# A change to a kernel

A Trainium2 kernel in raw Bass. Each change is traced through the code before it is run; then its result is given, and at the end why.

## The inputs

The reference program's inputs, by name, type and shape:

~~~text
L0_attn_x: float32 [4, 1024, 128]
L0_attn_W_in: float32 [384, 128]
L0_attn_W_out: float32 [128, 192]
L0_attn_conv_w: float32 [192, 1, 3]
L0_attn_conv_b: float32 [192]
L0_attn_dt_w: float32 [192, 192]
L0_attn_dt_b: float32 [192]
L0_attn_A: float32 [192]
L0_attn_Dp: float32 [192]
L0_ffn_gate_w: float32 [8, 128]
L0_ffn_w1: float32 [8, 128, 128]
L0_ffn_b1: float32 [8, 128]
L0_ffn_w2: float32 [8, 128, 128]
L0_ffn_b2: float32 [8, 128]
L0_ffn_w3: float32 [8, 128, 128]
L0_ffn_b3: float32 [8, 128]
L0_ffn_sw1: float32 [128, 128]
L0_ffn_sb1: float32 [128]
L0_ffn_sw2: float32 [128, 128]
L0_ffn_sb2: float32 [128]
L0_ffn_sw3: float32 [128, 128]
L0_ffn_sb3: float32 [128]
~~~

## The kernel

This version passes the check below.

~~~python
from contextlib import ExitStack
import numpy as np
import concourse.bass as bass
from concourse import mybir
ALU = mybir.AluOpType
ACT = mybir.ActivationFunctionType
F32 = mybir.dt.float32
F32R = mybir.dt.float32r
P = 128
T = 512
NCH = T // P
EPS = 1e-5
W0, W1, W2, CB, DTB, AC, DP = range(7)
def build(nc, x, xT, w_in, w_out, w_dt, chan, gate, w1, w3, w2, b1, b3, b2, sb2, out):
    tokens = x.shape[0]
    NB = tokens // T
    DI = w_out.shape[0]
    CR = DI - P
    NE = gate.shape[1]
    NX = NE + 1
    LAST = NB - 1
    rows = (P, CR)
    x_chunks = x.rearrange("(b c p) d -> b p c d", c=NCH, p=P)
    out_chunks = out.rearrange("(b c p) d -> b p c d", c=NCH, p=P)
    with ExitStack() as ctx:
        def sb(name, shape, dt=F32):
            return ctx.enter_context(nc.sbuf_tensor(name, shape, dt))
        def bank(name):
            return ctx.enter_context(nc.psum_tensor(name, [P, T], F32))
        def sem(name):
            return ctx.enter_context(nc.semaphore(name))
        win_raw = sb("win_raw", [P, 2 * DI])
        win_h, win_l = sb("win_h", [P, 2 * DI], F32R), sb("win_l", [P, 2 * DI], F32R)
        wdt_raw = sb("wdt_raw", [P, 2, 2 * P])
        wdt_h, wdt_l = sb("wdt_h", [P, 2, 2 * P], F32R), sb("wdt_l", [P, 2, 2 * P], F32R)
        wout = sb("wout", [P, 2, P])
        cv = sb("cv", [P, 2, 7])
        wgate = sb("wgate", [P, NE])
        w13_raw = sb("w13_raw", [P, 2, NX, P])
        w13_h, w13_l = sb("w13_h", [P, 2, NX, P], F32R), sb("w13_l", [P, 2, NX, P], F32R)
        w2_sb = sb("w2_sb", [P, NX, P])
        b13 = sb("b13", [P, 2, NX])
        b2_raw = sb("b2_raw", [P, P])
        b2_h, b2_l = sb("b2_h", [P, P], F32R), sb("b2_l", [P, P], F32R)
        ident = sb("ident", [P, P])
        pick_raw = sb("pick_raw", [P, NE, P])
        pick = sb("pick", [P, NE, P], F32R)
        zeros = sb("zeros", [P, T])
        group_keep = sb("group_keep", [P, NCH * NE])
        minus_half = sb("minus_half", [P, NCH])
        xw = sb("xw", [P, 2, T + 2])
        xh, xl = sb("xh", [P, 2, T + 2], F32R), sb("xl", [P, 2, T + 2], F32R)
        craw = sb("craw", [P, 2, T + 2])
        tap = sb("tap", [P, 2, T])
        conv = sb("conv", [P, 2, T])
        xconv = sb("xconv", [P, 2, 2, T])
        sz = sb("sz", [P, 2, 2, T])
        xc_h = sb("xc_h", [P, 2, 2, T], F32R)
        xc_l = sb("xc_l", [P, 2, T], F32R)
        mag = sb("mag", [P, 2, T])
        pos = sb("pos", [P, 2, T])
        dt = sb("dt", [P, 2, 2, T])
        ae = sb("ae", [P, 2, 2, T])
        x_tm = sb("x_tm", [P, 2, NCH, P])
        csum = sb("csum", [P, 2, 2, T])
        y = sb("y", [P, 2, T])
        r = sb("r", [P, NCH, P])
        stats = sb("stats", [P, NCH, 6])
        mv = sb("mv", [P, NCH, 2])
        ve = sb("ve", [P, NCH])
        rstd = sb("rstd", [P, NCH])
        x1T = sb("x1T", [P, 2, T])
        x1h, x1l = sb("x1h", [P, 2, T], F32R), sb("x1l", [P, 2, T], F32R)
        lg = sb("lg", [P, NCH, NE])
        top = sb("top", [P, NCH, 8])
        shifted = sb("shifted", [P, NCH, NE])
        ex = sb("ex", [P, NCH, NE])
        above, level, order, wanted = (sb(n, [P, NCH, NE]) for n in ("above", "level", "order", "wanted"))
        n_above = sb("n_above", [P, NCH])
        den, rden = sb("den", [P, NCH]), sb("rden", [P, NCH])
        comb = sb("comb", [P, NCH, P])
        cT = sb("cT", [P, 2, T], F32R)
        s_act = sb("s_act", [P, 2, T])
        hu = sb("hu", [P, 2, T])
        h = sb("h", [P, 3, T])
        fin = sb("fin", [P, T])
        stats2 = sb("stats2", [P, NCH, 6])
        mv2 = sb("mv2", [P, NCH, 2])
        ve2 = sb("ve2", [P, NCH])
        rstd2 = sb("rstd2", [P, NCH])
        neg_mean = sb("neg_mean", [P, NCH])
        shift2 = sb("shift2", [P, NCH])
        o_tm = sb("o_tm", [P, 2, NCH, P])
        bG, bU, bC, bY, m0, m1, m2, m3 = (bank(n) for n in ("bG", "bU", "bC", "bY", "m0", "m1", "m2", "m3"))
        ld_win, ld_small, ld_wdt, ld_wout, ld_w13, ld_w2, ld_b2 = (
            sem(n) for n in ("ld_win", "ld_small", "ld_wdt", "ld_wout", "ld_w13", "ld_w2", "ld_b2"))
        z_window, z_pool, z_dve = sem("z_window"), sem("z_pool"), sem("z_dve")
        c_ident, c_pickraw = sem("c_ident"), sem("c_pickraw")
        c_winh, c_winl, c_wdth, c_wdtl, c_w13h, c_w13l, c_pick, c_b2h, c_b2l = (
            sem(n) for n in ("c_winh", "c_winl", "c_wdth", "c_wdtl", "c_w13h", "c_w13l", "c_pick", "c_b2h", "c_b2l"))
        xw_in = [sem("xw_in0"), sem("xw_in1")]
        x_in = [sem("x_in0"), sem("x_in1")]
        o_out = [sem("o_out0"), sem("o_out1")]
        (f_xh, f_xl, f_proj, f_raw, f_cv, f_sx, f_lowA, f_lowC, f_B, f_szC, f_szA, f_dtm, f_v, f_e, f_L, f_dt,
         f_ae) = (
            sem(n) for n in ("f_xh", "f_xl", "f_proj", "f_raw", "f_cv", "f_sx", "f_lowA", "f_lowC", "f_B", "f_szC",
                             "f_szA", "f_dtm", "f_v", "f_e", "f_L", "f_dt", "f_ae"))
        (s_wd, s_g, s_cs, s_y1, s_y2, s_y, s_op, s_r, s_bn, s_mv, s_ve, s_rs, s_x1, s_xt, s_x1h, s_x1l, s_lg,
         s_l, s_d, s_ex, s_gate, s_cc, s_ct, s_cT) = (
            sem(n) for n in ("s_wd", "s_g", "s_cs", "s_y1", "s_y2", "s_y", "s_op", "s_r", "s_bn", "s_mv", "s_ve",
                             "s_rs", "s_x1", "s_xt", "s_x1h", "s_x1l", "s_lg", "s_l", "s_d", "s_ex", "s_gate",
                             "s_cc", "s_ct", "s_cT"))
        (e_g, e_u, e_cb, e_s, e_hu, e_h, e_y, e_yd, e_f, n_t, n_bn, n_mv, n_ve, n_rs, n_sh, n_o) = (
            sem(n) for n in ("e_g", "e_u", "e_cb", "e_s", "e_hu", "e_h", "e_y", "e_yd", "e_f", "n_t", "n_bn",
                             "n_mv", "n_ve", "n_rs", "n_sh", "n_o"))
        def wait(eng, s, v):
            if not (isinstance(v, int) and v <= 0):
                eng.wait_ge(s, v)
        block = ctx.enter_context(nc.Block())
        @block.sync
        def _(sp):
            sp.dma_start(win_raw[:], w_in).then_inc(ld_win, 16)
            def load_window(j):
                p = j % 2
                wait(sp, f_xl, j - 1)
                if j == 0 or j == 1:
                    sp.wait_ge(z_window, 1)
                if p == 0:
                    dst, src = xw[:, p, 1:T + 2], xT[:, j * T:(j + 1) * T + 1]
                else:
                    dst, src = xw[:, p, 0:T + 1], xT[:, j * T - 1:(j + 1) * T]
                sp.dma_start(dst, src).then_inc(xw_in[p], 16)
            load_window(0)
            sp.dma_start(cv[:, 0, :], chan[0:P, :]).then_inc(ld_small, 16)
            sp.dma_start(cv[0:CR, 1, :], chan[P:DI, :]).then_inc(ld_small, 16)
            sp.dma_start(b13[:, 0, :], b1).then_inc(ld_small, 16)
            sp.dma_start(b13[:, 1, :], b3).then_inc(ld_small, 16)
            sp.wait_ge(z_dve, 1)
            sp.dma_start(wdt_raw[:, 0, 0:DI], w_dt[0:P, :]).then_inc(ld_wdt, 16)
            sp.dma_start(wdt_raw[0:CR, 1, 0:DI], w_dt[P:DI, :]).then_inc(ld_wdt, 16)
            sp.dma_start(wdt_raw[CR:2 * CR, 1, 0:DI], w_dt[P:DI, :]).then_inc(ld_wdt, 16)
            sp.dma_start(wout[:, 0, :], w_out[0:P, :]).then_inc(ld_wout, 16)
            sp.dma_start(wout[0:CR, 1, :], w_out[P:DI, :]).then_inc(ld_wout, 16)
            sp.dma_start(wgate[:], gate).then_inc(ld_wout, 16)
            load_window(1)
            for j in range(2):
                sp.dma_start(x_tm[:, j], x_chunks[j]).then_inc(x_in[j], 16)
            sp.dma_start(w13_raw[:, 0], w1).then_inc(ld_w13, 16)
            sp.dma_start(w13_raw[:, 1], w3).then_inc(ld_w13, 16)
            sp.dma_start(w2_sb[:], w2).then_inc(ld_w2, 16)
            sp.wait_ge(z_pool, 1)
            sp.dma_start(b2_raw[0:NE, :], b2).then_inc(ld_b2, 16)
            sp.dma_start(b2_raw[NE:2 * NE, :], b2).then_inc(ld_b2, 16)
            sp.dma_start(b2_raw[2 * NE:2 * NE + 1, :], sb2).then_inc(ld_b2, 16)
            for s in range(NB + 3):
                j = s + 2
                if j < NB:
                    load_window(j)
                j = s + 1
                if 2 <= j < NB:
                    wait(sp, s_r, j - 1)
                    sp.dma_start(x_tm[:, j % 2], x_chunks[j]).then_inc(x_in[j % 2], 16)
                j = s - 3
                if j >= 0:
                    sp.wait_ge(n_o, j + 1)
                    sp.dma_start(out_chunks[j], o_tm[:, j % 2]).then_inc(o_out[j % 2], 16)
            for p in range(2):
                sp.wait_ge(o_out[p], 16 * NB // 2)
        @block.tensor
        def _(pe):
            def mm3(dst, wh, wl, mh, ml, start=True, stop=True):
                pe.matmul(dst, wh, mh, start=start, stop=False)
                pe.matmul(dst, wh, ml, start=False, stop=False)
                return pe.matmul(dst, wl, mh, start=False, stop=stop)
            def f_project(j):
                p = j % 2
                if j == 0:
                    pe.wait_ge(c_winl, 1)
                pe.wait_ge(f_xl, j + 1)
                for t, dst in ((0, m0), (1, m1)):
                    wait(pe, f_v, 2 * (j - 1) + t + 1)
                    c = slice(t * P, (t + 1) * P)
                    mm3(dst[:], win_h[:, c], win_l[:, c], xh[:, p, 1:T + 1], xl[:, p, 1:T + 1]).then_inc(f_proj, 1)
                wait(pe, f_szA, j)
                for t in range(2):
                    c = slice(t * P, (t + 1) * P)
                    last = mm3(m2[:, 2 * t:2 * t + 2], win_h[:, c], win_l[:, c],
                               xh[:, p, 0:T + 2:T + 1], xl[:, p, 0:T + 2:T + 1])
                last.then_inc(f_proj, 1)
            def f_project_z(j):
                p = j % 2
                wait(pe, s_l, j)
                pe.wait_ge(f_raw, 2 * j + 2)
                c = slice(2 * P, 3 * P)
                mm3(m2[:], win_h[:, c], win_l[:, c], xh[:, p, 1:T + 1], xl[:, p, 1:T + 1]).then_inc(f_B, 1)
            def f_dt_product(j):
                p = j % 2
                if j == 0:
                    pe.wait_ge(c_wdtl, 1)
                pe.wait_ge(f_sx, 2 * j + 2)
                pe.wait_ge(f_lowA, j + 1)
                pe.wait_ge(f_lowC, j + 1)
                pe.wait_ge(f_szC, j + 1)
                for t, dst in ((0, m0), (1, m1)):
                    c = slice(t * P, (t + 1) * P)
                    mm3(dst[:], wdt_h[:, 0, c], wdt_l[:, 0, c], xc_h[:, p, 0], xc_l[:, p], stop=False)
                    pe.matmul(dst[:], wdt_h[:, 1, c], xc_h[:, p, 1], start=False, stop=False)
                    pe.matmul(dst[:], wdt_l[:, 1, c], xc_h[:, p, 1], start=False, stop=True).then_inc(f_dtm, 1)
            def s_project(j):
                pe.wait_ge(s_y, 2 * j + 2)
                pe.wait_ge(f_raw, min(2 * (j + 2), 2 * NB))
                if j == 0:
                    pe.wait_ge(ld_wout, 48)
                for c in range(NCH):
                    k = slice(c * P, (c + 1) * P)
                    pe.matmul(m2[:, k], y[:, 0, k], wout[:, 0, :], start=True, stop=False)
                    last = pe.matmul(m2[:, k], y[:, 1, k], wout[:, 1, :], start=False, stop=True)
                last.then_inc(s_op, 1)
            def s_turn(j):
                pe.wait_ge(s_x1, j + 1)
                wait(pe, n_o, j - 1)
                for c in range(NCH):
                    k = slice(c * P, (c + 1) * P)
                    last = pe.transpose(m3[:, k], r[:, c, :], ident[:])
                last.then_inc(s_xt, 1)
            def s_route(j):
                p = j % 2
                pe.wait_ge(s_x1h, j + 1)
                pe.wait_ge(s_r, j + 1)
                for c in range(NCH):
                    last = pe.matmul(m2[:, c * NE:(c + 1) * NE], x1T[:, p, c * P:(c + 1) * P], wgate[:],
                                     start=True, stop=True)
                last.then_inc(s_lg, 1)
            def s_turn_weights(j):
                pe.wait_ge(s_cc, j + 1)
                for c in range(NCH):
                    k = slice(c * P, (c + 1) * P)
                    last = pe.transpose(m3[:, k], comb[:, c, :], ident[:])
                last.then_inc(s_ct, 1)
            def e_up(j, k):
                p = j % 2
                e = (k - 1) % NX
                if j == 0 and k == 0:
                    pe.wait_ge(c_w13l, 1)
                if k == 0:
                    pe.wait_ge(s_x1l, j + 1)
                wait(pe, e_s, NX * j + k)
                mm3(bG[:], w13_h[:, 0, e], w13_l[:, 0, e], x1h[:, p], x1l[:, p]).then_inc(e_g, 1)
                wait(pe, e_hu, NX * j + k)
                mm3(bU[:], w13_h[:, 1, e], w13_l[:, 1, e], x1h[:, p], x1l[:, p]).then_inc(e_u, 1)
            def e_spread(j, k):
                e = (k - 1) % NX
                if k == 1:
                    pe.wait_ge(s_cT, j + 1)
                    if j == 0:
                        pe.wait_ge(c_pick, 1)
                wait(pe, e_h, NE * j + k - 1)
                pe.matmul(bC[:], pick[:, e], cT[:, j % 2], start=True, stop=True).then_inc(e_cb, 1)
            def e_down(j, k):
                e = (k - 1) % NX
                if k == 0:
                    pe.wait_ge(e_hu, NX * j + 1)
                    wait(pe, e_f, j)
                    if j == 0:
                        pe.wait_ge(ld_w2, 16)
                else:
                    pe.wait_ge(e_h, NE * j + k)
                pe.matmul(bY[:], w2_sb[:, e], h[:, k % 3], start=(k == 0), stop=False).then_inc(e_y, 1)
            def e_bias(j):
                p = j % 2
                if j == 0:
                    pe.wait_ge(c_b2l, 1)
                pe.matmul(bY[:], b2_h[:], cT[:, p], start=False, stop=False)
                pe.matmul(bY[:], b2_l[:], cT[:, p], start=False, stop=True).then_inc(e_yd, 1)
            def n_turn(j):
                pe.wait_ge(e_f, j + 1)
                pe.wait_ge(s_cT, min(j + 2, NB))
                for c in range(NCH):
                    k = slice(c * P, (c + 1) * P)
                    last = pe.transpose(m3[:, k], fin[:, k], ident[:])
                last.then_inc(n_t, 1)
            pe.wait_ge(c_ident, 1)
            for s in range(NB + 3):
                F, S, E, N = s < NB, 1 <= s <= NB, 2 <= s <= NB + 1, s >= 3
                for k in range(NX):
                    if E:
                        e_up(s - 2, k)
                        if k >= 2:
                            e_down(s - 2, k - 2)
                            e_spread(s - 2, k - 1)
                    if k == 0 and N:
                        n_turn(s - 3)
                    if k == 1 and F:
                        f_project(s)
                    if k == 2 and S:
                        s_project(s - 1)
                    if k == 4 and S:
                        s_turn(s - 1)
                    if k == 4 and F:
                        f_dt_product(s)
                    if k == 5 and S:
                        s_route(s - 1)
                    if k == 6 and F:
                        f_project_z(s)
                if E:
                    e_spread(s - 2, 8)
                    e_down(s - 2, 7)
                if S:
                    s_turn_weights(s - 1)
                if E:
                    e_down(s - 2, 8)
                    e_bias(s - 2)
        @block.scalar
        def _(act):
            def split_window(j):
                p = j % 2
                act.wait_ge(xw_in[p], 16 * (j // 2 + 1))
                wait(act, f_B, j - 1)
                act.activation(xh[:, p], xw[:, p], ACT.Copy).then_inc(f_xh, 1)
            def f_taps(j):
                p = j % 2
                if j == 0:
                    act.wait_ge(ld_small, 4 * 16)
                act.wait_ge(f_proj, 3 * j + 3)
                wait(act, f_cv, 4 * j)
                for t, src in ((0, m0), (1, m1)):
                    n = rows[t]
                    act.activation(craw[0:n, t, 1:T + 1], src[0:n, :], ACT.Copy)
                    act.activation(craw[0:n, t, 0:T + 2:T + 1], m2[0:n, 2 * t:2 * t + 2], ACT.Copy)
                    act.activation(tap[0:n, t], src[0:n, :], ACT.Identity, scale=cv[0:n, t, W1:W1 + 1],
                                   bias=cv[0:n, t, CB:CB + 1]).then_inc(f_raw, 1)
                wait(act, s_y, 2 * (j - 1))
                act.activation(sz[0:CR, p, 1], m1[CR:2 * CR, :], ACT.Silu).then_inc(f_szC, 1)
            def f_silu(j):
                p = j % 2
                wait(act, f_dtm, 2 * (j - 1))
                for t in range(2):
                    n = rows[t]
                    act.wait_ge(f_cv, 4 * j + 3 + t)
                    act.activation(xconv[0:n, p, t], conv[0:n, t], ACT.Silu)
                    act.activation(xc_h[0:n, p, t], conv[0:n, t], ACT.Silu).then_inc(f_sx, 1)
            def f_silu_z(j):
                act.wait_ge(f_B, j + 1)
                act.activation(sz[:, j % 2, 0], m2[:], ACT.Silu).then_inc(f_szA, 1)
            def f_parts(j):
                for t, src in ((0, m0), (1, m1)):
                    n, bias = rows[t], cv[0:rows[t], t, DTB:DTB + 1]
                    act.wait_ge(f_dtm, 2 * j + t + 1)
                    wait(act, f_dt, 2 * (j - 1) + t + 1)
                    act.activation(mag[0:n, t], src[0:n, :], ACT.Abs, bias=bias)
                    act.activation(pos[0:n, t], src[0:n, :], ACT.Relu, bias=bias).then_inc(f_v, 1)
            def f_softplus(j):
                p = j % 2
                for t in range(2):
                    n = rows[t]
                    act.wait_ge(f_v, 2 * j + t + 1)
                    act.activation(mag[0:n, t], mag[0:n, t], ACT.Exp, scale=-1.0).then_inc(f_e, 1)
                for t in range(2):
                    n = rows[t]
                    act.wait_ge(f_e, 2 * j + t + 1)
                    act.activation(mag[0:n, t], mag[0:n, t], ACT.Ln, bias=1.0).then_inc(f_L, 1)
            def f_decay(j):
                p = j % 2
                for t in range(2):
                    n = rows[t]
                    act.wait_ge(f_dt, 2 * j + t + 1)
                    act.activation(ae[0:n, p, t], dt[0:n, p, t], ACT.Exp,
                                   scale=cv[0:n, t, AC:AC + 1]).then_inc(f_ae, 1)
            def s_exp(j):
                act.wait_ge(s_d, j + 1)
                act.activation(ex[:], shifted[:], ACT.Exp).then_inc(s_ex, 1)
            def n_norm(j):
                p = j % 2
                act.wait_ge(n_sh, j + 1)
                wait(act, o_out[p], 16 * (j // 2))
                for c in range(NCH):
                    last = act.activation(o_tm[:, p, c], m3[:, c * P:(c + 1) * P], ACT.Identity,
                                          scale=rstd2[:, c:c + 1], bias=shift2[:, c:c + 1])
                last.then_inc(n_o, 1)
            def s_copy(j):
                p = j % 2
                act.wait_ge(s_xt, j + 1)
                wait(act, e_f, j - 1)
                act.activation(x1T[:, p], m3[:], ACT.Copy)
                act.activation(x1h[:, p], m3[:], ACT.Copy).then_inc(s_x1h, 1)
            def s_copy_weights(j):
                p = j % 2
                act.wait_ge(s_ct, j + 1)
                wait(act, e_yd, j - 1)
                act.activation(cT[:, p], m3[:], ACT.Copy).then_inc(s_cT, 1)
            def e_silu(j, k):
                e = (k - 1) % NX
                act.wait_ge(e_g, NX * j + k + 1)
                wait(act, e_hu, NX * j + k - 1)
                act.activation(s_act[:, k % 2], bG[:], ACT.Silu, bias=b13[:, 0, e:e + 1]).then_inc(e_s, 1)
            act.wait_ge(ld_win, 16)
            act.activation(win_h[:], win_raw[:], ACT.Copy).then_inc(c_winh, 1)
            split_window(0)
            for s in range(NB + 3):
                F, S, E, N = s < NB, 1 <= s <= NB, 2 <= s <= NB + 1, s >= 3
                for k in range(NX):
                    if E:
                        e_silu(s - 2, k)
                    if k == 1 and F:
                        f_taps(s)
                    if k == 1 and N:
                        n_norm(s - 3)
                    if k == 2 and F:
                        f_silu(s)
                    if k == 4 and S:
                        s_copy(s - 1)
                    if k == 5 and F:
                        f_parts(s)
                    if k == 5 and (F or S):
                        act.preload_act_table_set("natural_log_exp_and_others")
                        if F:
                            f_softplus(s)
                        if S:
                            s_exp(s - 1)
                        if F:
                            f_decay(s)
                    if k == 6 and F:
                        f_silu_z(s)
                    if k == 7 and s + 1 < NB:
                        split_window(s + 1)
                    if s == 0 and k == 3:
                        act.wait_ge(ld_wdt, 48)
                        act.activation(wdt_h[:], wdt_raw[:], ACT.Copy).then_inc(c_wdth, 1)
                if S:
                    s_copy_weights(s - 1)
                if s == 0:
                    act.wait_ge(ld_w13, 32)
                    act.activation(w13_h[:].rearrange("p a e d -> p (a e d)"),
                                   w13_raw[:].rearrange("p a e d -> p (a e d)"), ACT.Copy).then_inc(c_w13h, 1)
                    act.wait_ge(c_pickraw, 2)
                    act.activation(pick[:].rearrange("p e d -> p (e d)"),
                                   pick_raw[:].rearrange("p e d -> p (e d)"), ACT.Copy).then_inc(c_pick, 1)
                    act.wait_ge(ld_b2, 48)
                    act.activation(b2_h[:], b2_raw[:], ACT.Copy).then_inc(c_b2h, 1)
        @block.vector
        def _(dve):
            gates = [0]
            def f_conv(j):
                wait(dve, f_sx, 2 * j)
                for t in range(2):
                    n = rows[t]
                    dve.wait_ge(f_raw, 2 * j + t + 1)
                    wait(dve, f_cv, 4 * j)
                    dve.scalar_tensor_tensor(out=conv[0:n, t], in0=craw[0:n, t, 0:T], scalar=cv[0:n, t, W0:W0 + 1],
                                             in1=tap[0:n, t], op0=ALU.mult, op1=ALU.add).then_inc(f_cv, 1)
                for t in range(2):
                    n = rows[t]
                    dve.wait_ge(f_cv, 4 * j + t + 1)
                    dve.scalar_tensor_tensor(out=conv[0:n, t], in0=craw[0:n, t, 2:T + 2],
                                             scalar=cv[0:n, t, W2:W2 + 1], in1=conv[0:n, t],
                                             op0=ALU.mult, op1=ALU.add).then_inc(f_cv, 1)
            def f_low(j):
                p = j % 2
                dve.wait_ge(f_sx, 2 * j + 2)
                wait(dve, f_dtm, 2 * (j - 1))
                dve.tensor_tensor(xc_h[CR:2 * CR, p, 1], xconv[0:CR, p, 1], xc_h[0:CR, p, 1].bitcast(F32),
                                  ALU.subtract).then_inc(f_lowC, 1)
            def f_soft(j):
                p = j % 2
                for t in range(2):
                    n = rows[t]
                    dve.wait_ge(f_L, 2 * j + t + 1)
                    wait(dve, s_g, 2 * (j - 2) + t + 1)
                    dve.tensor_tensor(dt[0:n, p, t], pos[0:n, t], mag[0:n, t], ALU.add).then_inc(f_dt, 1)
            def s_sum(j, t):
                p, n = j % 2, rows[t]
                dve.wait_ge(s_g, 2 * j + t + 1)
                wait(dve, s_cs, 2 * (j - 1) + t + 1)
                first = 0.0 if p == 0 else csum[0:n, 1 - p, t, T - 1:T]
                dve.tensor_tensor_scan(csum[0:n, p, t], dt[0:n, p, t], zeros[0:n], first,
                                       ALU.add, ALU.add).then_inc(s_cs, 1)
                dve.wait_ge(s_cs, 2 * j + t + 1)
                dve.tensor_tensor(ae[0:n, p, t], csum[0:n, p, t], ae[0:n, p, t], ALU.mult).then_inc(s_y1, 1)
                dve.wait_ge(s_y1, 2 * j + t + 1)
                dve.scalar_tensor_tensor(out=ae[0:n, p, t], in0=xconv[0:n, p, t], scalar=cv[0:n, t, DP:DP + 1],
                                         in1=ae[0:n, p, t], op0=ALU.mult, op1=ALU.add).then_inc(s_y2, 1)
            def s_stats(j):
                p = j % 2
                dve.wait_ge(s_op, j + 1)
                dve.wait_ge(x_in[p], 16 * (j // 2 + 1))
                wait(dve, s_xt, j)
                flat = r[:].rearrange("p c d -> p (c d)")
                dve.tensor_tensor(flat, m2[:], x_tm[:, p].rearrange("p c d -> p (c d)"), ALU.add).then_inc(s_r, 1)
                dve.wait_ge(s_r, j + 1)
                for c in range(NCH):
                    last = dve.bn_stats(stats[:, c], r[:, c])
                last.then_inc(s_bn, 1)
                dve.wait_ge(s_bn, j + 1)
                for c in range(NCH):
                    last = dve.bn_aggr(mv[:, c], stats[:, c])
                last.then_inc(s_mv, 1)
            def s_norm(j):
                dve.wait_ge(s_rs, j + 1)
                for c in range(NCH):
                    last = dve.tensor_scalar(r[:, c], r[:, c], mv[:, c, 0:1], rstd[:, c:c + 1],
                                             ALU.subtract, ALU.mult)
                last.then_inc(s_x1, 1)
            flat = lambda t: t[:].rearrange("p c e -> p (c e)")
            def step(ins):
                gates[0] += 1
                ins.then_inc(s_gate, 1)
                dve.wait_ge(s_gate, gates[0])
            def s_gating(j):
                dve.wait_ge(s_lg, j + 1)
                dve.tensor_copy(flat(lg), m2[:, 0:NCH * NE]).then_inc(s_l, 1)
                dve.wait_ge(s_l, j + 1)
                for c in range(NCH):
                    last = dve.max(top[:, c], lg[:, c])
                step(last)
                best = top[:, :, 0:1].broadcast_to([P, NCH, NE])
                second = top[:, :, 1:2].broadcast_to([P, NCH, NE])
                dve.tensor_tensor(shifted[:], lg[:], best, ALU.subtract).then_inc(s_d, 1)
                dve.tensor_tensor(above[:], lg[:], second, ALU.is_gt)
                dve.tensor_tensor(n_above[:], top[:, :, 0], top[:, :, 1], ALU.is_gt)
                step(dve.tensor_tensor(level[:], lg[:], second, ALU.is_equal))
                step(dve.tensor_tensor_scan(flat(order), group_keep[:], flat(level), 0.0, ALU.mult, ALU.add))
                step(dve.tensor_tensor(order[:], order[:], n_above[:].unsqueeze(2).broadcast_to([P, NCH, NE]), ALU.add))
                step(dve.scalar_tensor_tensor(out=flat(wanted), in0=flat(order), scalar=2.0, in1=flat(level),
                                              op0=ALU.is_le, op1=ALU.mult))
                step(dve.tensor_tensor(wanted[:], wanted[:], above[:], ALU.add))
            def s_gating_end(j):
                dve.wait_ge(s_ex, j + 1)
                dve.tensor_tensor(wanted[:], wanted[:], ex[:], ALU.mult)
                step(dve.tensor_reduce(den[:], ex[:], mybir.AxisListType.X, ALU.add))
                step(dve.reciprocal(rden[:], den[:]))
                step(dve.tensor_tensor(wanted[:], wanted[:], rden[:].unsqueeze(2).broadcast_to([P, NCH, NE]), ALU.mult))
                wait(dve, s_ct, j)
                step(dve.tensor_copy(comb[:, :, 0:NE].bitcast(F32R), wanted[:]))
                dve.tensor_tensor(comb[:, :, NE:2 * NE].bitcast(F32R), wanted[:], comb[:, :, 0:NE],
                                  ALU.subtract).then_inc(s_cc, 1)
            def e_gate(j, k):
                e = (k - 1) % NX
                dve.wait_ge(e_s, NX * j + k + 1)
                dve.wait_ge(e_u, NX * j + k + 1)
                if k == 0:
                    wait(dve, e_y, NX * j - 2)
                else:
                    wait(dve, e_h, NE * j + k - 2)
                dve.scalar_tensor_tensor(out=h[:, 0] if k == 0 else hu[:, k % 2], in0=bU[:],
                                         scalar=b13[:, 1, e:e + 1], in1=s_act[:, k % 2],
                                         op0=ALU.add, op1=ALU.mult).then_inc(e_hu, 1)
            def e_weigh(j, k):
                dve.wait_ge(e_hu, NX * j + k + 1)
                dve.wait_ge(e_cb, NE * j + k)
                wait(dve, e_y, NX * j + k - 2)
                dve.tensor_tensor(h[:, k % 3], hu[:, k % 2], bC[:], ALU.mult).then_inc(e_h, 1)
            def e_sum(j):
                dve.wait_ge(e_yd, j + 1)
                wait(dve, n_t, j)
                dve.tensor_tensor(fin[:], bY[:], x1T[:, j % 2], ALU.add).then_inc(e_f, 1)
            def n_stats(j):
                dve.wait_ge(n_t, j + 1)
                for c in range(NCH):
                    last = dve.bn_stats(stats2[:, c], m3[:, c * P:(c + 1) * P])
                last.then_inc(n_bn, 1)
                dve.wait_ge(n_bn, j + 1)
                for c in range(NCH):
                    last = dve.bn_aggr(mv2[:, c], stats2[:, c])
                last.then_inc(n_mv, 1)
            dve.memset(wdt_raw[:], 0.0)
            dve.memset(wout[:], 0.0).then_inc(z_dve, 1)
            dve.memset(y[CR:P, 1], 0.0)
            dve.memset(zeros[:], 0.0)
            dve.memset(comb[:], 0.0)
            dve.memset(group_keep[:], 1.0).then_inc(z_dve, 1)
            dve.wait_ge(z_dve, 2)
            dve.memset(group_keep[:, 0:NCH * NE:NE], 0.0)
            dve.memset(comb[:, :, 2 * NE:2 * NE + 1], 1.0).then_inc(z_dve, 1)
            dve.wait_ge(c_winh, 1)
            dve.tensor_tensor(win_l[:], win_raw[:], win_h[:].bitcast(F32), ALU.subtract).then_inc(c_winl, 1)
            dve.wait_ge(ld_small, 4 * 16)
            dve.wait_ge(z_dve, 3)
            for s in range(NB + 3):
                F, S, E, N = s < NB, 1 <= s <= NB, 2 <= s <= NB + 1, s >= 3
                if N:
                    e_sum(s - 3)
                for k in range(NX):
                    if E:
                        e_gate(s - 2, k)
                        if k >= 2:
                            e_weigh(s - 2, k - 1)
                    if k == 0 and S:
                        s_sum(s - 1, 0)
                    if k == 0 and N:
                        n_stats(s - 3)
                    if k == 1 and S:
                        s_sum(s - 1, 1)
                    if k == 1 and F:
                        f_conv(s)
                    if k == 2 and F:
                        f_low(s)
                    if k == 3 and S:
                        s_stats(s - 1)
                        s_norm(s - 1)
                    if k == 5 and S:
                        s_gating(s - 1)
                    if k == 5 and F:
                        f_soft(s)
                    if k == 6 and S:
                        s_gating_end(s - 1)
                    if s == 0 and k == 3:
                        dve.wait_ge(c_wdth, 1)
                        dve.tensor_tensor(wdt_l[:], wdt_raw[:], wdt_h[:].bitcast(F32), ALU.subtract).then_inc(c_wdtl, 1)
                if E:
                    e_weigh(s - 2, NE)
        @block.gpsimd
        def _(pool):
            def split_low(j):
                p = j % 2
                pool.wait_ge(f_xh, j + 1)
                wait(pool, f_B, j - 1)
                pool.tensor_tensor(xl[:, p], xw[:, p], xh[:, p].bitcast(F32), ALU.subtract).then_inc(f_xl, 1)
            def f_low(j):
                p = j % 2
                pool.wait_ge(f_sx, 2 * j + 1)
                wait(pool, f_dtm, 2 * j)
                pool.tensor_tensor(xc_l[:, p], xconv[:, p, 0], xc_h[:, p, 0].bitcast(F32),
                                   ALU.subtract).then_inc(f_lowA, 1)
            def s_weigh(j, t):
                p, n = j % 2, rows[t]
                pool.wait_ge(f_ae, 2 * j + t + 1)
                pool.tensor_tensor(dt[0:n, p, t], dt[0:n, p, t], xconv[0:n, p, t], ALU.mult).then_inc(s_wd, 1)
                pool.wait_ge(s_wd, 2 * j + t + 1)
                pool.tensor_tensor(dt[0:n, p, t], dt[0:n, p, t], ae[0:n, p, t], ALU.mult).then_inc(s_g, 1)
            def s_z(j, t):
                p, n = j % 2, rows[t]
                pool.wait_ge(s_y2, 2 * j + t + 1)
                wait(pool, s_op, j)
                if j == 0:
                    pool.wait_ge(z_dve, 2)
                pool.tensor_tensor(y[0:n, t], ae[0:n, p, t], sz[0:n, p, t], ALU.mult).then_inc(s_y, 1)
            def inv_std(j, have, mean_var, shifted_var, eps_done, count, result, done):
                pool.wait_ge(have, j + 1)
                pool.tensor_scalar(shifted_var[:], mean_var[:, :, 1], EPS, 1.0, ALU.add, ALU.mult).then_inc(eps_done, 1)
                pool.wait_ge(eps_done, count)
                pool.tensor_tensor(result[:], shifted_var[:], minus_half[:], ALU.pow).then_inc(done, 1)
            def n_shift(j):
                pool.tensor_scalar(neg_mean[:], mv2[:, :, 0], -1.0, 1.0, ALU.mult, ALU.mult).then_inc(n_ve, 1)
                pool.wait_ge(n_ve, 2 * j + 2)
                pool.wait_ge(n_rs, j + 1)
                pool.tensor_tensor(shift2[:], neg_mean[:], rstd2[:], ALU.mult).then_inc(n_sh, 1)
            def s_low(j):
                p = j % 2
                pool.wait_ge(s_x1h, j + 1)
                wait(pool, e_yd, j - 1)
                pool.tensor_tensor(x1l[:, p], x1T[:, p], x1h[:, p].bitcast(F32), ALU.subtract).then_inc(s_x1l, 1)
            pool.memset(xw[:, :, 0:T + 2:T + 1], 0.0).then_inc(z_window, 1)
            pool.memset(ident[:], 0.0)
            pool.memset(pick_raw[:], 0.0)
            pool.memset(b2_raw[:], 0.0)
            pool.memset(minus_half[:], -0.5).then_inc(z_pool, 1)
            pool.wait_ge(z_pool, 1)
            pool.affine_select(out=ident[:], in_=ident[:], compare_op=ALU.not_equal, fill=1.0, base=0,
                               pattern=[[-1, P]], channel_multiplier=1).then_inc(c_ident, 1)
            pool.affine_select(out=pick_raw[:], in_=pick_raw[:], compare_op=ALU.not_equal, fill=1.0, base=0,
                               pattern=[[-1, NE], [0, P]], channel_multiplier=1).then_inc(c_pickraw, 1)
            pool.wait_ge(c_pickraw, 1)
            pool.affine_select(out=pick_raw[:], in_=pick_raw[:], compare_op=ALU.not_equal, fill=1.0, base=-NE,
                               pattern=[[-1, NE], [0, P]], channel_multiplier=1).then_inc(c_pickraw, 1)
            split_low(0)
            for s in range(NB + 3):
                F, S, E, N = s < NB, 1 <= s <= NB, 2 <= s <= NB + 1, s >= 3
                if S:
                    s_z(s - 1, 0)
                if N:
                    inv_std(s - 3, n_mv, mv2, ve2, n_ve, 2 * (s - 3) + 1, rstd2, n_rs)
                    n_shift(s - 3)
                if S:
                    s_z(s - 1, 1)
                if F:
                    f_low(s)
                if S:
                    inv_std(s - 1, s_mv, mv, ve, s_ve, s, rstd, s_rs)
                    s_low(s - 1)
                if s + 1 < NB:
                    split_low(s + 1)
                if F:
                    s_weigh(s, 0)
                    s_weigh(s, 1)
                if s == 0:
                    pool.wait_ge(c_w13h, 1)
                    pool.tensor_tensor(w13_l[:].rearrange("p a e d -> p (a e d)"),
                                       w13_raw[:].rearrange("p a e d -> p (a e d)"),
                                       w13_h[:].bitcast(F32).rearrange("p a e d -> p (a e d)"),
                                       ALU.subtract).then_inc(c_w13l, 1)
                    pool.wait_ge(c_b2h, 1)
                    pool.tensor_tensor(b2_l[:], b2_raw[:], b2_h[:].bitcast(F32), ALU.subtract).then_inc(c_b2l, 1)
def kernel(**inputs):
    import concourse.bacc as bacc
    from concourse.bass_utils import run_bass_kernel_spmd
    i = {k.replace("L0_", ""): np.asarray(v) for k, v in inputs.items()}
    B, L, D = i["attn_x"].shape
    DI = i["attn_W_out"].shape[1]
    x = i["attn_x"].reshape(B * L, D)
    w_in = i["attn_W_in"]
    w_in = np.concatenate([w_in[:P], w_in[P:DI], w_in[DI + P:], w_in[DI:DI + P]])
    stack = lambda routed, shared: np.concatenate([i[routed], i[shared][None]]).swapaxes(0, 1)
    arrays = {
        "x": x,
        "xT": x.T,
        "w_in": w_in.T,
        "w_out": i["attn_W_out"].T,
        "w_dt": i["attn_dt_w"].T,
        "chan": np.stack([*i["attn_conv_w"][:, 0].T, i["attn_conv_b"], i["attn_dt_b"], i["attn_A"], i["attn_Dp"]], 1),
        "gate": i["ffn_gate_w"].T,
        "w1": stack("ffn_w1", "ffn_sw1"),
        "w3": stack("ffn_w3", "ffn_sw3"),
        "w2": stack("ffn_w2", "ffn_sw2"),
        "b1": stack("ffn_b1", "ffn_sb1"),
        "b3": stack("ffn_b3", "ffn_sb3"),
        "b2": i["ffn_b2"],
        "sb2": i["ffn_sb2"][None],
    }
    arrays = {f"{k}_dram": np.ascontiguousarray(v) for k, v in arrays.items()}
    nc = bacc.Bacc("TRN2", target_bir_lowering=False, num_devices=1)
    args = [nc.dram_tensor(k, a.shape, mybir.dt.from_np(a.dtype), kind="ExternalInput").ap()
            for k, a in arrays.items()]
    out = nc.dram_tensor("out_dram", (B * L, D), F32, kind="ExternalOutput").ap()
    build(nc, *args, out)
    got = run_bass_kernel_spmd(nc, [arrays], core_ids=[0]).results[0]["out_dram"]
    return got.reshape(B, L, D)
~~~

## The check

Each version is built for the chip and then run in the instruction-level simulator with its race detector on. The run must end, and the outputs must be finite and agree with the reference within bounds. A version can fail by a data race, a semaphore race, a deadlock, NaN or inf, wrong values, a read of memory that it has not written, or a refusal by the build. The simulator fills memory that was never written with NaN and refuses most reads of bytes that still belong to an earlier tile.

## Change 1, to the kernel above

~~~diff
--- before.py
+++ after.py
@@ -152,7 +152,7 @@
             sp.dma_start(b2_raw[0:NE, :], b2).then_inc(ld_b2, 16)
             sp.dma_start(b2_raw[NE:2 * NE, :], b2).then_inc(ld_b2, 16)
             sp.dma_start(b2_raw[2 * NE:2 * NE + 1, :], sb2).then_inc(ld_b2, 16)
-            for s in range(NB + 3):
+            for s in range(NB + 4):
                 j = s + 2
                 if j < NB:
                     load_window(j)
@@ -160,7 +160,7 @@
                 if 2 <= j < NB:
                     wait(sp, s_r, j - 1)
                     sp.dma_start(x_tm[:, j % 2], x_chunks[j]).then_inc(x_in[j % 2], 16)
-                j = s - 3
+                j = s - 4
                 if j >= 0:
                     sp.wait_ge(n_o, j + 1)
                     sp.dma_start(out_chunks[j], o_tm[:, j % 2]).then_inc(o_out[j % 2], 16)
@@ -179,6 +179,8 @@
                 pe.wait_ge(f_xl, j + 1)
                 for t, dst in ((0, m0), (1, m1)):
                     wait(pe, f_v, 2 * (j - 1) + t + 1)
+                    if t == 1:
+                        wait(pe, s_r, j - 1)
                     c = slice(t * P, (t + 1) * P)
                     mm3(dst[:], win_h[:, c], win_l[:, c], xh[:, p, 1:T + 1], xl[:, p, 1:T + 1]).then_inc(f_proj, 1)
                 wait(pe, f_szA, j)
@@ -189,7 +191,7 @@
                 last.then_inc(f_proj, 1)
             def f_project_z(j):
                 p = j % 2
-                wait(pe, s_l, j)
+                wait(pe, s_l, j - 1)
                 pe.wait_ge(f_raw, 2 * j + 2)
                 c = slice(2 * P, 3 * P)
                 mm3(m2[:], win_h[:, c], win_l[:, c], xh[:, p, 1:T + 1], xl[:, p, 1:T + 1]).then_inc(f_B, 1)
@@ -208,17 +210,17 @@
                     pe.matmul(dst[:], wdt_l[:, 1, c], xc_h[:, p, 1], start=False, stop=True).then_inc(f_dtm, 1)
             def s_project(j):
                 pe.wait_ge(s_y, 2 * j + 2)
-                pe.wait_ge(f_raw, min(2 * (j + 2), 2 * NB))
+                pe.wait_ge(f_v, min(2 * (j + 2), 2 * NB))
                 if j == 0:
                     pe.wait_ge(ld_wout, 48)
                 for c in range(NCH):
                     k = slice(c * P, (c + 1) * P)
-                    pe.matmul(m2[:, k], y[:, 0, k], wout[:, 0, :], start=True, stop=False)
-                    last = pe.matmul(m2[:, k], y[:, 1, k], wout[:, 1, :], start=False, stop=True)
+                    pe.matmul(m1[:, k], y[:, 0, k], wout[:, 0, :], start=True, stop=False)
+                    last = pe.matmul(m1[:, k], y[:, 1, k], wout[:, 1, :], start=False, stop=True)
                 last.then_inc(s_op, 1)
             def s_turn(j):
                 pe.wait_ge(s_x1, j + 1)
-                wait(pe, n_o, j - 1)
+                wait(pe, s_cT, j)
                 for c in range(NCH):
                     k = slice(c * P, (c + 1) * P)
                     last = pe.transpose(m3[:, k], r[:, c, :], ident[:])
@@ -226,13 +228,14 @@
             def s_route(j):
                 p = j % 2
                 pe.wait_ge(s_x1h, j + 1)
-                pe.wait_ge(s_r, j + 1)
+                pe.wait_ge(f_raw, min(2 * (j + 3), 2 * NB))
                 for c in range(NCH):
                     last = pe.matmul(m2[:, c * NE:(c + 1) * NE], x1T[:, p, c * P:(c + 1) * P], wgate[:],
                                      start=True, stop=True)
                 last.then_inc(s_lg, 1)
             def s_turn_weights(j):
                 pe.wait_ge(s_cc, j + 1)
+                wait(pe, n_o, j - 1)
                 for c in range(NCH):
                     k = slice(c * P, (c + 1) * P)
                     last = pe.transpose(m3[:, k], comb[:, c, :], ident[:])
@@ -274,42 +277,41 @@
                 pe.matmul(bY[:], b2_l[:], cT[:, p], start=False, stop=True).then_inc(e_yd, 1)
             def n_turn(j):
                 pe.wait_ge(e_f, j + 1)
-                pe.wait_ge(s_cT, min(j + 2, NB))
+                pe.wait_ge(s_x1h, min(j + 3, NB))
                 for c in range(NCH):
                     k = slice(c * P, (c + 1) * P)
                     last = pe.transpose(m3[:, k], fin[:, k], ident[:])
                 last.then_inc(n_t, 1)
             pe.wait_ge(c_ident, 1)
-            for s in range(NB + 3):
-                F, S, E, N = s < NB, 1 <= s <= NB, 2 <= s <= NB + 1, s >= 3
+            for s in range(NB + 4):
+                F, S, R, E, N = s < NB, 1 <= s <= NB, 2 <= s <= NB + 1, 3 <= s <= NB + 2, s >= 4
                 for k in range(NX):
                     if E:
-                        e_up(s - 2, k)
+                        e_up(s - 3, k)
                         if k >= 2:
-                            e_down(s - 2, k - 2)
-                            e_spread(s - 2, k - 1)
-                    if k == 0 and N:
-                        n_turn(s - 3)
+                            e_down(s - 3, k - 2)
+                            e_spread(s - 3, k - 1)
+                    if k == 1 and R:
+                        s_turn(s - 2)
                     if k == 1 and F:
                         f_project(s)
-                    if k == 2 and S:
+                    if k == 3 and R:
+                        s_route(s - 2)
+                    if k == 3 and N:
+                        n_turn(s - 4)
+                    if k == 5 and F:
+                        f_project_z(s)
+                        f_dt_product(s)
+                    if k == 6 and S:
                         s_project(s - 1)
-                    if k == 4 and S:
-                        s_turn(s - 1)
-                    if k == 4 and F:
-                        f_dt_product(s)
-                    if k == 5 and S:
-                        s_route(s - 1)
-                    if k == 6 and F:
-                        f_project_z(s)
                 if E:
-                    e_spread(s - 2, 8)
-                    e_down(s - 2, 7)
-                if S:
-                    s_turn_weights(s - 1)
+                    e_spread(s - 3, NE)
+                    e_down(s - 3, NX - 2)
+                if R:
+                    s_turn_weights(s - 2)
                 if E:
-                    e_down(s - 2, 8)
-                    e_bias(s - 2)
+                    e_down(s - 3, NX - 1)
+                    e_bias(s - 3)
         @block.scalar
         def _(act):
             def split_window(j):
@@ -366,7 +368,7 @@
                     act.wait_ge(f_dt, 2 * j + t + 1)
                     act.activation(ae[0:n, p, t], dt[0:n, p, t], ACT.Exp,
                                    scale=cv[0:n, t, AC:AC + 1]).then_inc(f_ae, 1)
-            def s_exp(j):
+            def r_exp(j):
                 act.wait_ge(s_d, j + 1)
                 act.activation(ex[:], shifted[:], ACT.Exp).then_inc(s_ex, 1)
             def n_norm(j):
@@ -396,38 +398,38 @@
             act.wait_ge(ld_win, 16)
             act.activation(win_h[:], win_raw[:], ACT.Copy).then_inc(c_winh, 1)
             split_window(0)
-            for s in range(NB + 3):
-                F, S, E, N = s < NB, 1 <= s <= NB, 2 <= s <= NB + 1, s >= 3
+            for s in range(NB + 4):
+                F, S, R, E, N = s < NB, 1 <= s <= NB, 2 <= s <= NB + 1, 3 <= s <= NB + 2, s >= 4
                 for k in range(NX):
                     if E:
-                        e_silu(s - 2, k)
+                        e_silu(s - 3, k)
+                    if k == 0 and E:
+                        s_copy_weights(s - 3)
                     if k == 1 and F:
                         f_taps(s)
-                    if k == 1 and N:
-                        n_norm(s - 3)
-                    if k == 2 and F:
+                    if k == 2 and R:
+                        s_copy(s - 2)
+                    if k == 3 and F:
                         f_silu(s)
-                    if k == 4 and S:
-                        s_copy(s - 1)
+                    if k == 3 and s == 0:
+                        act.wait_ge(ld_wdt, 48)
+                        act.activation(wdt_h[:], wdt_raw[:], ACT.Copy).then_inc(c_wdth, 1)
                     if k == 5 and F:
                         f_parts(s)
-                    if k == 5 and (F or S):
+                    if k == 5 and (F or R):
                         act.preload_act_table_set("natural_log_exp_and_others")
                         if F:
                             f_softplus(s)
-                        if S:
-                            s_exp(s - 1)
+                        if R:
+                            r_exp(s - 2)
                         if F:
                             f_decay(s)
                     if k == 6 and F:
                         f_silu_z(s)
-                    if k == 7 and s + 1 < NB:
+                    if k == 7 and N:
+                        n_norm(s - 4)
+                    if k == 8 and s + 1 < NB:
                         split_window(s + 1)
-                    if s == 0 and k == 3:
-                        act.wait_ge(ld_wdt, 48)
-                        act.activation(wdt_h[:], wdt_raw[:], ACT.Copy).then_inc(c_wdth, 1)
-                if S:
-                    s_copy_weights(s - 1)
                 if s == 0:
                     act.wait_ge(ld_w13, 32)
                     act.activation(w13_h[:].rearrange("p a e d -> p (a e d)"),
@@ -485,7 +487,7 @@
                 dve.wait_ge(x_in[p], 16 * (j // 2 + 1))
                 wait(dve, s_xt, j)
                 flat = r[:].rearrange("p c d -> p (c d)")
-                dve.tensor_tensor(flat, m2[:], x_tm[:, p].rearrange("p c d -> p (c d)"), ALU.add).then_inc(s_r, 1)
+                dve.tensor_tensor(flat, m1[:], x_tm[:, p].rearrange("p c d -> p (c d)"), ALU.add).then_inc(s_r, 1)
                 dve.wait_ge(s_r, j + 1)
                 for c in range(NCH):
                     last = dve.bn_stats(stats[:, c], r[:, c])
@@ -575,39 +577,40 @@
             dve.tensor_tensor(win_l[:], win_raw[:], win_h[:].bitcast(F32), ALU.subtract).then_inc(c_winl, 1)
             dve.wait_ge(ld_small, 4 * 16)
             dve.wait_ge(z_dve, 3)
-            for s in range(NB + 3):
-                F, S, E, N = s < NB, 1 <= s <= NB, 2 <= s <= NB + 1, s >= 3
+            for s in range(NB + 4):
+                F, S, R, E, N = s < NB, 1 <= s <= NB, 2 <= s <= NB + 1, 3 <= s <= NB + 2, s >= 4
                 if N:
-                    e_sum(s - 3)
+                    e_sum(s - 4)
                 for k in range(NX):
                     if E:
-                        e_gate(s - 2, k)
+                        e_gate(s - 3, k)
                         if k >= 2:
-                            e_weigh(s - 2, k - 1)
-                    if k == 0 and S:
+                            e_weigh(s - 3, k - 1)
+                    if k == 1 and S:
                         s_sum(s - 1, 0)
-                    if k == 0 and N:
-                        n_stats(s - 3)
-                    if k == 1 and S:
+                    if k == 2 and F:
+                        f_conv(s)
+                    if k == 3 and S:
                         s_sum(s - 1, 1)
-                    if k == 1 and F:
-                        f_conv(s)
-                    if k == 2 and F:
+                    if k == 4 and F:
                         f_low(s)
-                    if k == 3 and S:
-                        s_stats(s - 1)
-                        s_norm(s - 1)
-                    if k == 5 and S:
-                        s_gating(s - 1)
+                    if k == 4 and s == 0:
+                        dve.wait_ge(c_wdth, 1)
+                        dve.tensor_tensor(wdt_l[:], wdt_raw[:], wdt_h[:].bitcast(F32), ALU.subtract).then_inc(c_wdtl, 1)
+                    if k == 4 and R:
+                        s_gating(s - 2)
+                    if k == 5 and N:
+                        n_stats(s - 4)
                     if k == 5 and F:
                         f_soft(s)
-                    if k == 6 and S:
-                        s_gating_end(s - 1)
-                    if s == 0 and k == 3:
-                        dve.wait_ge(c_wdth, 1)
-                        dve.tensor_tensor(wdt_l[:], wdt_raw[:], wdt_h[:].bitcast(F32), ALU.subtract).then_inc(c_wdtl, 1)
+                    if k == 7 and S:
+                        s_stats(s - 1)
+                    if k == 7 and R:
+                        s_gating_end(s - 2)
+                    if k == 8 and S:
+                        s_norm(s - 1)
                 if E:
-                    e_weigh(s - 2, NE)
+                    e_weigh(s - 3, NE)
         @block.gpsimd
         def _(pool):
             def split_low(j):
@@ -663,25 +666,27 @@
             pool.affine_select(out=pick_raw[:], in_=pick_raw[:], compare_op=ALU.not_equal, fill=1.0, base=-NE,
                                pattern=[[-1, NE], [0, P]], channel_multiplier=1).then_inc(c_pickraw, 1)
             split_low(0)
-            for s in range(NB + 3):
-                F, S, E, N = s < NB, 1 <= s <= NB, 2 <= s <= NB + 1, s >= 3
+            for s in range(NB + 4):
+                F, S, R, E, N = s < NB, 1 <= s <= NB, 2 <= s <= NB + 1, 3 <= s <= NB + 2, s >= 4
                 if S:
                     s_z(s - 1, 0)
-                if N:
-                    inv_std(s - 3, n_mv, mv2, ve2, n_ve, 2 * (s - 3) + 1, rstd2, n_rs)
-                    n_shift(s - 3)
-                if S:
-                    s_z(s - 1, 1)
+                if R:
+                    s_low(s - 2)
                 if F:
                     f_low(s)
                 if S:
+                    s_z(s - 1, 1)
+                if N:
+                    inv_std(s - 4, n_mv, mv2, ve2, n_ve, 2 * (s - 4) + 1, rstd2, n_rs)
+                    n_shift(s - 4)
+                if F:
+                    s_weigh(s, 0)
+                if S:
                     inv_std(s - 1, s_mv, mv, ve, s_ve, s, rstd, s_rs)
-                    s_low(s - 1)
+                if F:
+                    s_weigh(s, 1)
                 if s + 1 < NB:
                     split_low(s + 1)
-                if F:
-                    s_weigh(s, 0)
-                    s_weigh(s, 1)
                 if s == 0:
                     pool.wait_ge(c_w13h, 1)
                     pool.tensor_tensor(w13_l[:].rearrange("p a e d -> p (a e d)"),
~~~

### Trace

1. Inventory in diff order.
 - SP: NB+4 trips, store index s-4 (o_tm, n_o, o_out).
 - f_project: added `wait(pe, s_r, j - 1)` before m1. f_project_z: s_l wait becomes j-1 (m2).
 - s_project: bank m2→m1, f_raw wait becomes f_v.
 - s_turn: n_o wait becomes s_cT j (m3). s_route: s_r wait becomes f_raw up to 2(j+3) (m2).
 - s_turn_weights: gains n_o j-1. n_turn: s_cT wait becomes s_x1h min(j+3, NB).
 - PE, ACT, DVE, Pool loops: stages F(s), S(s-1), R(s-2), E(s-3), N(s-4), with new k slots. s_exp is renamed r_exp at its definition and its call.
 - s_stats reads m1.

2. SP. At step s, x_tm for block s+1 waits s_r ≥ s, so s_stats(s-1) has read that slot. At step 4 the store of block 0 waits n_o ≥ 1; at NB+3 block NB-1 waits n_o ≥ NB. n_norm(j) waits o_out ≥ 16*(j//2), so each slot's store is complete. All NB blocks are stored, and the final o_out counts hold.

3. Bank m1. Within step s: f_project(s), f_taps reads, f_dt_product(s) after f_szC, f_parts reads, s_project(s-1), s_stats(s-1) reads. Can s_project overwrite the dt product? With j=s-1 it waits f_v ≥ 2(s+1), which is both f_parts(s). Can f_project(s) overwrite an unread s_project(s-2)? s_r ≥ s-1 means s_stats(s-2) has read it. For s=2 that is s_r ≥ 1, block 0.

4. Last trip on m1: at step NB no f_project separates s_project(NB-2) from s_project(NB-1). Is the read by s_stats(NB-2) ordered? s_project(NB-1) waits s_y ≥ 2NB; s_z waits s_y2; that comes from s_sum(NB-1), which DVE issues after its own `dve.wait_ge(s_r, j + 1)` in s_stats(NB-2). Ordered.

5. Bank m2. In step s: f_project edges at k=1, f_taps reads, s_route(s-2) at k=3, s_gating reads, f_project_z(s) at k=5, f_silu_z reads. s_route with j=s-2 waits f_raw ≥ 2(s+1), f_taps(s) finished. f_project_z(s) waits s_l ≥ s-1, s_gating(s-2) copied. f_project(s+1) waits f_szA ≥ s+1. All three turnovers are covered.

6. Does s_route(NB-2), at step NB, outrun f_silu_z(NB-1)? It carries no f_szA wait. It waits s_x1h ≥ NB-1, raised by s_copy at ACT step NB, k=2, after f_silu_z at step NB-1, k=6. The Trainium skill's TensorE page gives ACT a strict FIFO queue, and its PSUM page attaches completion increments to the engine instruction. s_route(NB-1) at NB+1 waits s_x1h ≥ NB, through s_xt and s_x1 from s_norm(NB-1), DVE step NB, k=8. s_gating(NB-2) was at k=4 of that step and DVE waited its s_l. Closed.

7. Bank m3. Order: s_turn(s-2), s_copy, n_turn(s-4), n_stats and n_norm, s_turn_weights(s-2), s_copy_weights at step s+1, k=0. s_turn(s-2) waits s_cT ≥ s-2, copy of block s-3. n_turn(s-4) waits s_x1h ≥ s-1, copy of s-2. s_turn_weights(s-2) waits n_o ≥ s-3, n_norm(s-4), itself behind n_sh and n_stats.

8. Ends of m3. At NB+2, n_turn(NB-2) waits e_f ≥ NB-1 and s_x1h ≥ NB, neither of which covers s_copy_weights(NB-1); m3 holds the weights of block NB-1. But e_spread(NB-1, 1) runs at loop k=2 and waits s_cT ≥ NB before k=3. At NB+3, n_turn(NB-1) has no n_o wait while n_norm(NB-2) reads m3. It waits e_f ≥ NB: e_sum needs e_yd, which needs the last e_h and thus e_gate(8), which needs e_silu(NB-1, 8), issued by ACT at k=8 after n_norm at k=7. The chain closes, though narrowly.

9. SBUF slots under the longer pipeline. x1T[p] and x1h[p]: s_copy(j) waits e_f ≥ j-1, so block j-2 is summed and its experts and s_low are complete. x1l and cT wait e_yd ≥ j-1. r: s_stats(j) waits s_xt ≥ j, so s_turn(j-1) has read it; that implies s_x1 for mv and rstd. comb waits s_ct ≥ j. shifted/ex: gating_end(j-1) waited s_ex before gating(j), and r_exp(j) waits s_d after it. rstd2/shift2/mv2: n_turn(j+1) follows n_norm(j) through s_copy in ACT order, or through s_cT and e_f at the ends.

10. F and S slots. xconv[p] of j-2: last reader s_sum(j-2, 1) at DVE step j-1, k=3; f_silu(j) waits f_cv from f_conv(j) at step j. ae and sz: f_taps waits s_y ≥ 2(j-1). dt: f_soft waits s_g of j-2, while the scan reading dt is earlier on DVE, which waited that scan's s_cs in s_sum.

11. Cycle search, middle step.
 - PE k=1: s_turn needs s_cT, from ACT k=0, fed by the previous step's s_turn_weights.
 - PE k=3: s_route needs ACT k=2. PE k=5: f_project_z needs DVE k=4 gating, fed by that s_route; f_dt_product needs ACT k=3, DVE k=4 and Pool f_low, which follows s_low(s-2) (ACT k=2).
 - ACT k=5 needs PE k=5, r_exp needs DVE k=4, f_decay needs DVE k=5 f_soft. PE k=6 needs Pool s_z(s-1, 1), from DVE k=3, and f_v.
 - DVE k=7 needs PE k=6 and ACT k=5. DVE k=8 s_norm needs Pool inv_std behind s_weigh(s,0), which needs f_ae from ACT k=5.
 - ACT k=7 n_norm needs Pool behind n_mv from DVE k=5, from PE k=3. No edge points back.

12. Expert interleave: e_up(k) needs e_s and e_hu of k-1, both issued at the start of ACT and DVE slot k-1. e_spread(8) needs e_weigh(7) at DVE k=8. No cycle there.

13. Startup: s=0 moves wdt_h after f_silu(0) and wdt_l to DVE k=4, both before f_dt_product(0)'s completion needs them. At s=1 and s=2 negative counts are skipped by `wait`. w13 and b2 splits finish well before E at s=3. New m1 operand is fp32 PSUM with one SBUF tensor, legal for DVE.

14. Weighing: every new bank turnover has a direct wait or a chain. The riskiest access is the final n_turn write to m3 at NB+3; the line closing it is `pe.wait_ge(e_f, j + 1)`, via the e_silu issued after n_norm. No fault is found, so the forecast is a pass, with residual risk in the drain trips.

Verdict before the run: it passes the check (chance of passing: 90 in 100).

### Result

The version passed the check.

## Why change 1 passed

A near version deadlocked:

~~~text
DeadlockException: Deadlock detected!
simulate(): machine quiescent with 48 timeline(s) still parked — deadlock:
  core 0 I-1762: parked on SemWait { wait: SyncWait { sync_type: semaphore, id: 142, ant_name: Some("f_dt"), wait_mode: sem_ge_imm, wait_value: Some(7), wait_reg: None }, receive_overhead_ns: 8 }
  core 0 I-2490: parked on SemWait { wait: SyncWait { sync_type: semaphore, id: 171, ant_name: Some("e_s"), wait_mode: sem_ge_imm, wait_value: Some(7), wait_reg: None }, receive_overhead_ns: 11 }
[cut]
~~~

From that version to this one:

~~~diff
--- before.py
+++ after.py
@@ -602,5 +602,5 @@
                     if k == 5 and N:
                         n_stats(s - 4)
-                    if k == 6 and F:
+                    if k == 5 and F:
                         f_soft(s)
                     if k == 7 and S:
~~~

The spot that the near version breaks is the circular traffic between ACT and DVE in slot 5. On ACT, `f_decay(s)` is issued at `k == 5` and waits `f_dt`, which only `f_soft` on DVE increments. ACT cannot reach `e_silu(s - 3, 6)` until that wait is met. DVE begins every expert slot with `e_gate(s - 3, k)`, which waits `e_s`, incremented by `e_silu`.

In this version `if k == 5 and F:` puts `f_soft(s)` ahead of `e_gate(s - 3, 6)`. The gate before it, `e_gate(s - 3, 5)`, waits `e_s` for `e_silu(s - 3, 5)`, which ACT issues at the start of slot 5, before `f_decay`; its other waits, `e_u` and `e_h`, need nothing queued behind `f_decay` either. The cycle stays open.

The near version had `f_soft` at `k == 6`, behind `e_gate(s - 3, 6)`. Its message matches the first step with both F and E, s = 3. The wait `f_dt` ≥ 7 is `f_decay(3)`, t = 0: 2·3 + 0 + 1. The wait `e_s` ≥ 7 is `e_gate(0, 6)`: 0 + 6 + 1. ACT needs `f_soft(3)`, which sits behind that gate, and the gate needs `e_silu(0, 6)`, which sits behind `f_decay(3)`. The message prints both waits; the cycle comes from the code's program order on each engine. A run of either version on the chip: not run.

The trace in hindsight. The forecast was right. Step 11 decided it with "f_decay needs DVE k=5 f_soft" and "No edge points back". It named the exact edge, but compared slot numbers and did not write out that the `e_silu` which `e_gate` for slot 5 needs is issued before `f_decay`. Step 12 treated the expert waits apart from that edge. Step 14 ranked the last `n_turn` write to m3 as riskiest; the near run shows that a shift of one slot in `f_soft` is enough to deadlock. Step 13's "finish well before E at s=3" rests on expected timing; the lines that order it are `pe.wait_ge(c_w13l, 1)` and `pe.wait_ge(c_b2l, 1)`. The pass settles, for the simulator, the m1, m2 and m3 turnovers and the drain trips.

To carry over. When software-pipeline stages are moved between slots of in-order engine queues, check for each cross-engine wait that its producer stands before any instruction on its own queue that needs work queued behind the waiter, counting order inside the slot as well as slot numbers.
